# A change to a kernel

A Trainium2 kernel in raw Bass. Each change is traced through the code before it is run; then its result is given, and at the end why.

## The inputs

The reference program's inputs, by name, type and shape:

~~~text
L0_attn_hidden_states: float32 [8, 256, 256]
L0_attn_in_proj_w: float32 [4640, 256]
L0_attn_z_bias: float32 [256]
L0_attn_conv_w: float32 [4352, 4]
L0_attn_conv_b: float32 [4352]
L0_attn_D: float32 [32]
L0_attn_out_proj_w: float32 [256, 256]
L0_attn_norm1_w: float32 [256]
L0_attn_norm2_w: float32 [256]
L0_attn_gate_w: float32 [1024, 256]
L0_attn_up_w: float32 [1024, 256]
L0_attn_down_w: float32 [256, 1024]
L0_ffn_W: float32 [256, 256]
L0_ffn_gate_w: float32 [8, 256]
L0_ffn_A: float32 [8, 16, 256]
L0_ffn_B: float32 [8, 256, 16]
L1_attn_Wq: float32 [256, 256]
L1_attn_bq: float32 [256]
L1_attn_Wk: float32 [256, 256]
L1_attn_bk: float32 [256]
L1_attn_Wv: float32 [256, 256]
L1_attn_bv: float32 [256]
L1_attn_Wo: float32 [256, 256]
L1_attn_bo: float32 [256]
L1_ffn_router_w: float32 [64, 256]
L1_ffn_router_bias: float32 [64]
L1_ffn_gate_w: float32 [64, 64, 256]
L1_ffn_up_w: float32 [64, 64, 256]
L1_ffn_down_w: float32 [64, 256, 64]
L1_ffn_sh_gate_w: float32 [2, 256, 256]
L1_ffn_sh_up_w: float32 [2, 256, 256]
L1_ffn_sh_down_w: float32 [2, 256, 256]
~~~

## The kernel

This version passes the check below. Parts that the changes do not touch are left out, as marked.

~~~python
from contextlib import ExitStack
import concourse.bass as bass
from concourse import mybir
ALU = mybir.AluOpType
ACT = mybir.ActivationFunctionType
AX = mybir.AxisListType
F32 = mybir.dt.float32
BF16 = mybir.dt.bfloat16
U32 = mybir.dt.uint32
P = 128
D = 256
DC = D // P
SEQ = 256
TOKENS = 8 * SEQ
GROUP = 512
ROUNDS = TOKENS // GROUP
TILES = GROUP // P
# ... lines 18 to 26 left out
HALF = GROUP // 2
KEYS = P // 2
HKEYS = 32
TRI = 3 * P
# ... lines 31 to 37 left out
E1, TOPK, F1, CAP = 64, 4, 64, 32
SHF = 512
# ... lines 40 to 43 left out
EGROUPS = E1 // EG
class BankPlan:
# ... lines 46 to 49 left out
    def use(self, key, bank, r=0):
        if (key, r) in self.place:
            raise ValueError(f"{key} has its bank already")
        self.place[key, r] = (bank, self.count[bank])
        self.bank_of[key] = bank
        self.count[bank] += 1
    def __getitem__(self, key):
        return self.banks[self.bank_of[key]]
    def of(self, key, r):
        return self.banks[self.place[key, r][0]]
    def before(self, key, r):
        b, n = self.place[key, r]
        return self.drained_sems[b], self.base[b] + n + 1
    def full(self, key, r):
        b, n = self.place[key, r]
        return self.full_sems[b], self.base[b] + n + 1
    def drained(self, key, r):
        b, n = self.place[key, r]
        return self.drained_sems[b], self.base[b] + n + 2
    def fills(self, key, r=None):
        return self.full_sems[self.bank_of[key] if r is None else self.place[key, r][0]]
    def drains(self, key, r=None):
        return self.drained_sems[self.bank_of[key] if r is None else self.place[key, r][0]]
# ... lines 73 to 77 left out
def sandwich(nc, A, out):
    with ExitStack() as ctx:
# ... lines 80 to 92 left out
        full = [sem(f"bank_full{i}") for i in range(8)]
        drained = [sem(f"bank_drained{i}") for i in range(8)]
# ... lines 95 to 98 left out
        sh_dram = nc.dram_tensor("sh_dram", (TOKENS, D), F32, kind="Internal").ap()
# ... lines 100 to 117 left out
        w_out = sb("w_out", [P, DC, D])
# ... lines 119 to 123 left out
        att_rows = sb("att_rows", [P, 2, D])
        w_rt = sb("w_rt", [P, DC, E1])
        rt_bias = sb("rt_bias", [P, E1])
        w_sgu = sb("w_sgu", [P, DC, 2 * SHF])
        w_sdn = sb("w_sdn", [P, SHF // P, D])
# ... lines 129 to 131 left out
        uT = sb("uT", [P, DC, GROUP])
        uT_moe = sb("uT_moe", [P, DC, GROUP])
        h1 = sb("h1", [P, TILES, D])
        cstage = h1[:, :, :].rearrange("p (a t) d -> p a (t d)", a=2)
        x1 = sb("x1", [P, TILES, D])
        tmp = sb("tmp", [P, TILES, D])
        xf = sb("xf", [P, TILES, D])
# ... lines 139 to 151 left out
        xc = sb("xc", [P, DC, GROUP])
        sz = sb("sz", [P, DC, GROUP])
        yg = sb("yg", [P, DC, GROUP])
        x_pad = sb("x_pad", [P, TILES, QUADS * P + 32])
        bc = hf[:, 0:6, :].rearrange("p (s w) l -> p s w l", s=3)
        dec = sb("dec", [P, 6, TRI])
        turned_p = sb("turned_p", [P, 4, TRI])
# ... lines 159 to 169 left out
        nmax = sb("nmax", [P, 2, 2, P])
# ... lines 171 to 187 left out
        table = sb("table", [P, 3, EGROUPS])
# ... lines 189 to 211 left out
        prod = sz[:, :, :].rearrange("p a (b e) -> p (a b) e", e=E1).rearrange("p (t k) e -> p t k e", t=TILES)
        shared = dec[:, :, :].rearrange("p a b -> p (a b)")[:, 0:SHF // P * GROUP].rearrange("p (f n) -> p f n", n=GROUP)
        chosen = sb("chosen", [P, TILES, E1], BF16)
        before = sb("before", [P, TILES + 1, E1], BF16)
# ... lines 216 to 218 left out
        wts = sb("wts", [P, ROUNDS, TILES * TOPK])
        steps = [(p, b) for p in range(PAIRS - 2) for b in range(SEQS)] \
            + [(p, b) for b in range(SEQS) for p in (PAIRS - 2, PAIRS - 1)]
        step_of = {pb: g for g, pb in enumerate(steps)}
# ... lines 223 to 235 stand in the diff
        for j in range(2):
            plan.use(("T", "mix", j), 6 + j, -1)
        for r in range(ROUNDS):
# ... lines 239 to 260 left out
            for g, (p, b) in enumerate(steps):
# ... lines 262 to 266 left out
            if r > 0:
                plan.use(("SU", SHARED[0]), 1, r - 1)
            for j in range(2):
                plan.use(("T", "ffn", j), 2 + j, r)
            for f in range(FF // P):
# ... lines 272 to 285 stand in the diff
            for j in range(2):
                for c in range(DC):
# ... lines 288 to 336 left out
        CREDIT = 16
# ... lines 338 to 342 left out
        w_sem = {k: sem("in_" + k) for k in ("out", "ffn", "lora", "att", "moe")}
# ... lines 344 to 395 left out
        sh_out = sem("sh_out")
# ... lines 397 to 410 left out
        xg = [(xin, hn, xf, x1)[g // 4][:, g % 4, :] for g in range(EGROUPS)]
        xgT = [uT[:, i, :].rearrange("p (g k s) -> p g k s", g=2, k=DC) for i in range(2)]
        small = w_lora[:, :, :].rearrange("p k n -> p (k n)")
# ... lines 414 to 428 stand in the diff
                for home in (h1[:, :, :], hf[:, 6:8, :])]
        tail = BankPlan(banks, full, drained)
# ... lines 431 to 435 left out
            for g in (2 * p, 2 * p + 1):
                tail.use(("YO", g), 6 + g % 2)
# ... lines 438 to 443 stand in the diff
        sum_of = {i: sums[("SUM", i // 2)][:, i % 2 * D:(i % 2 + 1) * D] for i in range(TOKENS // P - 2)}
        sum_of[TOKENS // P - 2] = sums["lanes"][:, 0:D]
        sum_of[TOKENS // P - 1] = sums[("SUM", 0)][:, 0:D]
# ... lines 447 to 453 left out
        shx_in = [sem(f"shx_in{q}") for q in range(TOKENS // P // 4)]
# ... lines 455 to 473 left out
        def tail_sync(sp):
            sp.wait_ge(tidx_ready, 1)
            sp.wait_ge(top_ready.sem, top_ready.at(LAST, 1))
            sp.wait_ge(x3_out, 16 * ROUNDS + CREDIT)
# ... lines 478 to 483 stand in the diff
            for i in range(1, TOKENS // P, 2):
                load_results(sp, i)
# ... lines 486 to 489 left out
        def tail_tensor(pe):
            def turn(p):
# ... lines 492 to 499 left out
                mm.then_inc(tail.fills(("XG", p)), 1)
            def gate_up(p):
# ... lines 502 to 510 left out
                mm.then_inc(tail.fills(("GU", p)), 1)
            def turn_hidden(p):
                pe.wait_ge(*tail.drained(("GU", p), 0))
                pe.wait_ge(*tail.before(("HT", p), 0))
                pe.transpose(tail[("HT", p)][:, 0:P], eh[p % 2], ident[:, :]).then_inc(tail.fills(("HT", p)), 1)
            def down(p):
# ... lines 517 to 519 left out
                for e in range(EG):
                    rows = slice(CAP * e, CAP * (e + 1))
                    for i in range(2):
# ... lines 523 to 525 left out
                        if e == EG - 1:
                            mm.then_inc(tail.fills(("YO", 2 * p + i)), 1)
            turn(0)
            gate_up(0)
            for p in range(EPAIRS):
                if p + 1 < EPAIRS:
                    turn(p + 1)
                turn_hidden(p)
# ... lines 534 to 550 stand in the diff
            shared_rows(TOKENS // P - 2, True)
            for q, tiles in enumerate(sum_sets):
                for i in tiles:
                    acc = sum_of[i]
# ... lines 555 to 558 left out
                    for b in range(TOPK):
                        rows = slice(LANES * b, LANES * (b + 1))
                        mm = pe.matmul(acc[rows, :], stat[i // 8][:, i % 8, b, :], yk[i][:, b, :],
                                       start=False, stop=i == tiles[-1], skip_group_check=True)
                mm.then_inc(sum_done, 1)
        def tail_scalar(act, expert_exp):
            def turned_tokens(p):
                act.wait_ge(*tail.full(("XG", p), 0))
                act.activation(xgT[p % 2].rearrange("p g k s -> p (g k s)"), tail[("XG", p)][:, :], ACT.Copy)\
                    .then_inc(tail.drains(("XG", p)), 1)
            def gate(p):
                act.wait_ge(*tail.full(("GU", p), 0))
                act.activation(esg[p % 2], tail[("GU", p)][:, 0:2 * P].rearrange("p (g j) -> p g j", g=2)[:, :, 0:F1],
                               ACT.Silu).then_inc(e_silu.sem, 1)
            def turned_hidden(p):
                act.wait_ge(*tail.full(("HT", p), 0))
                act.activation(ehT[p % 2], tail[("HT", p)][:, 0:P], ACT.Copy).then_inc(tail.drains(("HT", p)), 1)
            turned_tokens(0)
            gate(0)
            for p in range(EPAIRS):
                if p + 1 < EPAIRS:
                    turned_tokens(p + 1)
                turned_hidden(p)
# ... lines 582 to 587 stand in the diff
                load_results(act, i)
            for q, tiles in enumerate(sum_sets[:-2]):
                act.wait_ge(shift2, q + 1)
# ... lines 591 to 595 left out
        def tail_pool(pool):
            def gather(g):
                if g == 12:
                    pool.wait_ge(x3_out, 16 * ROUNDS + CREDIT)
# ... lines 600 to 608 left out
            pool.wait_ge(xn_out, 16 * TOPK * ROUNDS + CREDIT)
# ... lines 610 to 626 left out
        def tail_vector(dve, shared_gate, take_shift, routed_chosen_logits, routed_top, routed_weights):
            def result_rows():
# ... lines 629 to 635 left out
                step(dve.scalar_tensor_tensor(row_f[:, :], table[:, 0, :], float(P * TOPK), table[:, 1, :],
                                              ALU.mult, ALU.add))
                step(dve.tensor_scalar(empty[:, :], table[:, 0, :], 0.0, float(NOWHERE), ALU.is_equal, ALU.mult))
                step(dve.scalar_tensor_tensor(row_f[:, :], table[:, 2, :], float(P), row_f[:, :], ALU.mult, ALU.add))
                dve.scalar_tensor_tensor(yidx[:, :], row_f[:, :], -float(P * TOPK), empty[:, :], ALU.add, ALU.add)\
                    .then_inc(yidx_ready, 1)
            def gate(p):
                dve.wait_ge(e_silu.sem, e_silu.at(0, p + 1))
                dve.tensor_tensor(eh[p % 2].rearrange("p (g f) -> p g f", g=2), esg[p % 2],
                                  tail[("GU", p)][:, 0:2 * P].rearrange("p (g j) -> p g j", g=2)[:, :, F1:P],
                                  ALU.mult).then_inc(tail.drains(("GU", p)), 1)
# ... lines 647 to 652 stand in the diff
                    dve.tensor_copy(yt[p % 4][:, i, :], tail[key][:, 0:D]).then_inc(tail.drains(key), 1)
            count = [0]
            def link2(ins):
# ... lines 656 to 658 left out
            def spread_weights(p):
                dve.tensor_tensor(spread[:, p * TILES:(p + 1) * TILES, :, :],
                                  wts[:, p, :].rearrange("p (t k) -> p t k", k=TOPK).unsqueeze(3)
# ... lines 662 to 667 stand in the diff
            for j in range(2):
                take_shift(j, 3).then_inc(x3_ready.sem, 1)
# ... lines 670 to 673 left out
            for g in range(2):
                shared_gate(g, 1, g, LAST)
# ... lines 676 to 678 left out
            for p in range(EPAIRS):
                if p + 1 < EPAIRS:
                    gate(p + 1)
                results(p)
                if p < LAST:
# ... lines 684 to 689 stand in the diff
                dve.tensor_tensor(stat[h], sums["lanes"][:, h * n * TOPK:(h + 1) * n * TOPK]
# ... lines 691 to 696 stand in the diff
                for i in tiles:
                    if len(tiles) == 1:
                        link2(dve.tensor_scalar(ot[i], sum_of[i], mv[:, i % TILES, 0:1], rs[:, i % TILES:i % TILES + 1],
                                                ALU.subtract, ALU.mult))
                        dve.tensor_tensor(ot[i], ot[i], shx[i][:, 1, :], ALU.add).then_inc(out_ready, 1)
                        continue
                    dve.wait_ge(based, i + 1)
                    dve.scalar_tensor_tensor(ot[i], sum_of[i], rs[:, i % TILES:i % TILES + 1],
                                             bases[i % len(bases)], ALU.mult, ALU.add).then_inc(out_ready, 1)
            for q, tiles in enumerate(sum_sets):
# ... lines 707 to 723 left out
        def tok(r, n=GROUP, o=0):
            return slice(r * GROUP + o, r * GROUP + o + n)
        @block.sync
        def _(sp):
            for b in drained:
                sp.sem_inc(b, 1)
            for free in (x3_out, sh_out, xn_out):
                sp.sem_inc(free, CREDIT)
            sp.dma_start(xin[:, :, :], A["x"][0:GROUP, :].rearrange("(t p) d -> p t d", p=P)).then_inc(x_in, 16)
# ... lines 733 to 743 left out
            def load_weights(g):
                if g == 1:
                    sp.dma_start(w_out[:, :, :], A["w_out"]).then_inc(w_sem["out"], 16)
# ... lines 747 to 756 left out
                if g == 11:
                    sp.dma_start(att_rows[:, :, :], A["att_rows"].broadcast_to([P, 2, D])).then_inc(w_sem["att"], 16)
                    sp.dma_start(w_rt[:, :, :], A["w_rt"]).then_inc(w_sem["moe"], 16)
                    sp.dma_start(rt_bias[:, :], A["rt_bias"].broadcast_to([P, E1])).then_inc(w_sem["moe"], 16)
                if g == 13:
                    sp.dma_start(w_sgu[:, :, :], A["w_sgu"]).then_inc(w_sem["moe"], 16)
                    sp.dma_start(w_sdn[:, :, :], A["w_sdn"]).then_inc(w_sem["moe"], 16)
            def fill_results(n):
                sp.dma_start(y_dram[n * GROUP:(n + 1) * GROUP, :].rearrange("(t p) d -> p t d", p=P),
                             xf[:, :, :]).then_inc(zero_filled, 16)
            def broadcast_rows(r):
# ... lines 768 to 774 left out
                if r > 1:
                    sp.wait_ge(sh_out, 16 * (r - 1) + CREDIT)
                    settle(sp)
                for g in range(2 * PAIRS):
                    p, b = steps[g]
                    h = head_of(p, 0)
                    if g == 3 and r > 0:
                        store_rows(r - 1)
                        sp.wait_ge(x3_out, 16 * r + CREDIT)
# ... lines 784 to 795 left out
                if r == 0:
                    sp.dma_start(xn_dram[0:P, :], xf[:, 0, :]).then_inc(zero_filled, 16)
            def store_rows(r):
                sp.wait_ge(u_ready.sem, u_ready.at(r, 8))
                settle(sp)
                lanes = xn_dram[tok(r, GROUP, P), :].rearrange("(t j b) d -> b j t d", j=LANES, b=TOPK)
                for b in range(TOPK):
                    sp.dma_start(lanes[b], xf[LANES * b:LANES * (b + 1), :, :]).then_inc(xn_out, 16)
                sp.wait_ge(x3_ready.sem, x3_ready.at(r, 2))
                settle(sp)
# ... lines 806 to 816 stand in the diff
                sp.wait_ge(zero_filled, ZERO_FILL)
                settle(sp)
                sp.dma_start(xf[:, :, :], A["x"][tok(r + 1), :]
                             .rearrange("(t p) d -> p t d", p=P)).then_inc(x_ahead, 16)
            def next_x(r):
                sp.wait_ge(x_free.sem, x_free.at(r, 2))
                settle(sp)
                sp.dma_start(xin[:, :, :], A["x"][tok(r + 1), :]
# ... lines 825 to 848 left out
        def transposes(pe, stage, n, src, j, r):
# ... lines 850 to 859 left out
            mm.then_inc(plan.fills(key, r), 1)
        def transposes_by_chunks(pe, stage, n, src, j, r):
            pe.wait_ge(u_ready.sem, u_ready.at(r, 2 * n - 1 + j))
            for c in range(DC):
# ... lines 864 to 868 left out
                mm.then_inc(plan.fills(key, r), 1)
        def linear(pe, key, w, cols, r):
# ... lines 871 to 874 left out
            mm.then_inc(plan.fills(key), 1)
        def first_linears(pe, stage, parts, r, turned_round):
            for j in range(2):
                pe.wait_ge(*plan.drained(("T", stage, j), turned_round))
                tokens = slice(j * HALF, (j + 1) * HALF)
                for key, w, cols in parts:
# ... lines 881 to 886 left out
                    if j == 1:
                        mm.then_inc(plan.fills(key), 1)
# ... lines 889 to 901 left out
        def _(pe):
# ... lines 903 to 916 left out
            def multiply_zeros(key, n, r):
                pe.wait_ge(*plan.before(key, r))
                for i in range(n):
                    mm = pe.matmul(plan.of(key, r)[:, :], zeros_bf[:, :], zeros_wide, start=True, stop=True)
# ... lines 921 to 926 stand in the diff
                pe.wait_ge(*plan.before(key, d))
# ... lines 928 to 934 stand in the diff
                for j in range(2):
                    pe.wait_ge(*plan.drained(("T", "moe", j), d))
                pe.wait_ge(*plan.before("R", d))
                for t in range(TILES):
                    for k in range(DC):
                        mm = pe.matmul(plan.of("R", d)[:, t * E1:(t + 1) * E1], uT_moe[:, k, t * P:(t + 1) * P],
                                       w_rt[:, k, :], start=k == 0, stop=k == DC - 1)
                mm.then_inc(plan.fills("R", d), 1)
            def shared_up(g, j, d):
                shared_hidden(g, j, d, ("SU",))
            def shared_hidden(g, j, d, names=("SG", "SU")):
                for name, o in (("SG", 2 * g * P), ("SU", SHF + 2 * g * P)):
                    if name not in names:
                        continue
                    key = (name, (g, j))
                    pe.wait_ge(*plan.before(key, d))
                    for i in range(2):
# ... lines 952 to 958 stand in the diff
                key = ("SD", j)
                if tiles[0] == 0:
                    for g in range(SHF // P // 2):
                        pe.wait_ge(*plan.drained(("SU", (g, j)), d))
                    pe.wait_ge(*plan.before(key, d))
                for i in tiles:
                    t = 2 * j + i
                    for f in range(SHF // P):
                        mm = pe.matmul(plan.of(key, d)[:, i * D:(i + 1) * D], shared[:, f, t * P:(t + 1) * P],
                                       w_sdn[:, f, :], start=f == 0, stop=f == SHF // P - 1)
                if tiles[-1] == 1:
                    mm.then_inc(plan.fills(key, d), 1)
            def positions(d):
# ... lines 972 to 978 left out
                mm.then_inc(plan.fills("pos"), 1)
            def last_positions(j):
# ... lines 981 to 990 left out
                mm.then_inc(plan.fills(key, LAST), 1)
            def add_to_table(d):
                pe.wait_ge(*plan.before("table", d))
# ... lines 994 to 1002 left out
                mm.then_inc(plan.fills("table"), 1)
# ... lines 1004 to 1008 left out
            for r in range(ROUNDS):
# ... lines 1010 to 1048 left out
                def add_y(p, b):
                    pe.wait_ge(*plan.drained(("CB", p, b), r))
                    ns = [2 * step_of[i, b] + e for i in (p - 1, p) for e in range(2)]
                    for i in range(2):
                        for n in ns:
# ... lines 1054 to 1061 left out
                            else:
                                pe.matmul(y[:, o + P:o + SEQ], x_block(2 * b + 1, q, hq),
                                          s[:, SEQ:TRI], start=False, stop=True,
                                          skip_group_check=True).then_inc(y_added.sem, 1)
# ... lines 1066 to 1099 left out
                                    pe.wait_ge(w_sem["moe"], 64)
# ... lines 1101 to 1114 left out
                def project_out(c, j):
                    for i in range(2):
                        t = 2 * j + i
                        mm = pe.matmul(plan[("O", j)][:, i * D:(i + 1) * D], yg[:, c, t * P:(t + 1) * P],
                                       w_out[:, c, :], start=c == 0 and i == 0, stop=c == DC - 1,
                                       skip_group_check=True)
                    if c == DC - 1:
                        mm.then_inc(plan.fills(("O", j)), 1)
# ... lines 1123 to 1146 left out
                for j in range(2):
# ... lines 1148 to 1155 left out
                    mm.then_inc(plan.fills(("F", j)), 1)
                pe.wait_ge(w_sem["lora"], 32)
                for j in range(2):
# ... lines 1159 to 1166 left out
                    for k in range(DC):
                        pe.wait_ge(*plan.drained(("T", "lora", j, k), r))
                        for t in (2 * j, 2 * j + 1):
                            if k == 0:
                                pe.wait_ge(*plan.before(("L", t), r))
                            mm = pe.matmul(plan[("L", t)][:, 0:LW], uT[:, k, t * P:(t + 1) * P],
# ... lines 1173 to 1179 stand in the diff
                    for t in (2 * j, 2 * j + 1):
                        pe.wait_ge(*plan.before(("LT", t), r))
                        pe.transpose(plan[("LT", t)][:, 0:P], hw[:, t, :], ident[:, :])\
                            .then_inc(plan.fills(("LT", t)), 1)
                    for t in (2 * j, 2 * j + 1):
                        pe.wait_ge(*plan.drained(("LT", t), r))
                        pe.matmul(plan[("L", t)][:, 0:D], hwT[:, t * P:(t + 1) * P], w_lb[:, :],
                                  start=False, stop=True, skip_group_check=True).then_inc(lora_added.sem, 1)
                    if r == 0:
# ... lines 1189 to 1195 stand in the diff
                    key, cols = (name, c, j), slice(j * HALF, (j + 1) * HALF)
                    pe.wait_ge(*plan.before(key, r))
                    for k in range(DC):
                        mm = pe.matmul(plan.of(key, r)[:, cols], w_att[:, k, "QK".index(name), c * P:(c + 1) * P],
                                       uT[:, k, cols], start=k == 0, stop=k == DC - 1)
                    mm.then_inc(plan.fills(key), 1)
                transposes_by_chunks(pe, "att", 3, u, 0, r)
                for k in range(DC):
                    pe.wait_ge(*plan.drained(("T", "att", 0, k), r))
                    for c in range(DC):
                        for name in "QK":
# ... lines 1207 to 1212 left out
                            if k == DC - 1:
                                mm.then_inc(plan.fills(key, r), 1)
                def values(j):
# ... lines 1216 to 1221 left out
                    mm.then_inc(plan.fills(("V", j)), 1)
                def scores(n, k):
# ... lines 1224 to 1239 left out
                    def part_of_scores(i, part):
                        h, rows = heads[i]
                        qh, kh = qT[e][rows, c, o:o + SEQ], kT[e][rows, c, o:o + SEQ]
                        if part == 0:
                            return pe.matmul(S[:, i, 0:P], qh[:, 0:P], kh[:, 0:P], start=False, stop=False,
                                             skip_group_check=True)
                        return pe.matmul(S[:, i, P:TRI], qh[:, P:SEQ], kh[:, 0:SEQ], start=False, stop=True,
                                         skip_group_check=True)
                    def part_of_turned(x, part):
                        h, rows = heads_t[x]
                        ST = plan.of(("ST", k, x), r)
                        qh, kh = qT[et][rows, ct, ot:ot + SEQ], kT[et][rows, ct, ot:ot + SEQ]
                        if part == 0:
                            pe.wait_ge(*plan.before(("ST", k, x), r))
                            pe.matmul(diagonals_apart(ST), kh[:, 0:P], qh[:, 0:SEQ], start=True, stop=False,
                                      skip_group_check=True)
                        else:
                            pe.matmul(ST[:, P:SEQ], kh[:, P:SEQ], qh[:, P:SEQ], start=False, stop=True,
                                      skip_group_check=True).then_inc(plan.fills(("ST", k, x), r), 1)
# ... lines 1259 to 1272 left out
                def add_o(four, parts=(0, 1)):
# ... lines 1274 to 1277 left out
                    for i in parts:
                        for k in (2 * four, 2 * four + 1):
                            b, c, e, heads = of_pair(k)
                            for x, (h, rows) in enumerate(heads):
# ... lines 1282 to 1287 left out
                                else:
                                    mm = pe.matmul(o[:, P:SEQ], v, probs[:, P:SEQ], start=False, stop=True,
                                                   skip_group_check=True)
# ... lines 1291 to 1374 left out
        def _(act):
            act.wait_ge(consts_in, 160)
            def turned(stage, j, r, scale=None):
                key = ("T", stage, j)
# ... lines 1379 to 1385 stand in the diff
                        ins = act.activation(uT[:, c, cols], plan.of(key, r)[:, c * HALF:(c + 1) * HALF],
                                             ACT.Copy, scale=chan[:, c, scale:scale + 1])
                ins.then_inc(plan.drains(key, r), 1)
            def turned_by_chunks(stage, j, r):
                for c in range(DC):
                    key = ("T", stage, j, c)
                    act.wait_ge(*plan.full(key, r))
                    act.activation(uT[:, c, j * HALF:(j + 1) * HALF], plan.of(key, r)[:, 0:HALF], ACT.Copy)\
                        .then_inc(plan.drains(key, r), 1)
# ... lines 1395 to 1401 left out
            def gated(gk, uk, i, r, d):
# ... lines 1403 to 1408 left out
                act.activation(sg[:, i % 2, :], plan.of((gk, f), d)[:, :], ACT.Silu)\
                    .then_inc(plan.drains((gk, f), d), 1)
            def shared_sum(j, d):
                key = ("SD", j)
                act.wait_ge(*plan.full(key, d))
                act.activation(tmp[:, H[j], :], plan.of(key, d)[:, :]
                               .rearrange("p (t d) -> p t d", t=2), ACT.Copy).then_inc(plan.drains(key, d), 1)
# ... lines 1416 to 1424 left out
            for r in range(ROUNDS):
# ... lines 1426 to 1496 left out
                if r > 1:
                    act.wait_ge(sh_out, 16 * (r - 1) + CREDIT)
# ... lines 1499 to 1520 left out
                for j in range(2):
# ... lines 1522 to 1524 left out
                    for t in (2 * j, 2 * j + 1):
                        act.wait_ge(*plan.full(("LT", t), r))
                        act.activation(hwT[:, t * P:(t + 1) * P], plan[("LT", t)][:, 0:P],
                                       ACT.Copy).then_inc(plan.drains(("LT", t)), 1)
                if r > 0:
                    shared_sum(0, r - 1)
                def keep_queries_or_keys(name, c, j):
                    key, cols = (name, c, j), slice(j * HALF, (j + 1) * HALF)
                    act.wait_ge(*plan.full(key, r))
                    for e in range(2):
                        if name == "Q":
                            ins = act.activation(qT[e][:, c, cols], plan.of(key, r)[:, cols], ACT.Identity,
                                                 bias=qbias[:, c, e:e + 1], scale=parity[:, 6 + e:7 + e])
                        else:
                            ins = act.activation(kT[e][:, c, cols], plan.of(key, r)[:, cols], ACT.Identity,
# ... lines 1540 to 1546 stand in the diff
                        keep_queries_or_keys(name, c, 0)
                turned("att", 1, r)
                keep_queries_or_keys("Q", 0, 1)
                for k in range(APAIRS):
                    if k >= 6:
                        act.wait_ge(*plan.full(("OT", (k - 6) // 2), r))
                    for x in range(2):
                        act.wait_ge(*plan.full(("ST", k, x), r))
                        act.activation(prT[k % 6][:, x, :], plan.of(("ST", k, x), r)[:, 0:TRI], ACT.Exp)\
                            .then_inc(plan.drains(("ST", k, x), r), 1)
# ... lines 1557 to 1563 left out
            def shared_silu(g, j):
                act.wait_ge(*plan.full(("SG", (g, j)), LAST))
                if j == 1:
                    act.wait_ge(*plan.drained(("SU", (g, 0)), LAST))
                act.activation(sg[:, g, :], plan.of(("SG", (g, j)), LAST)[:, :], ACT.Silu)\
                    .then_inc(plan.drains(("SG", (g, j)), LAST), 1)
            def kept_logits(j):
                key = ("R", j)
                act.wait_ge(ids_ready, j + 1)
                act.activation(lgt[:, H[j], :], plan.of(key, LAST)[:, 0:2 * E1].rearrange("p (t e) -> p t e", t=2),
                               ACT.Copy).then_inc(plan.drains(key, LAST), 1)
# ... lines 1575 to 1584 left out
        def _(pool):
# ... lines 1586 to 1594 left out
            pool.memset(table[:, :, :], 0.0).then_inc(pads_zero, 1)
# ... lines 1596 to 1600 left out
            pool.memset(xf[:, :, :], 0.0).then_inc(pads_zero, 1)
            pool.memset(nmax[:, :, :, :], 0.0).then_inc(pads_zero, 1)
# ... lines 1603 to 1700 left out
        def _(dve):
# ... lines 1702 to 1798 left out
            def shared_gate(g, j, sg_at, d):
                dve.wait_ge(*plan.drained(("SG", (g, j)), d))
                key = ("SU", (g, j))
                dve.wait_ge(*plan.full(key, d))
                dve.tensor_tensor(
                    shared[:, 2 * g:2 * g + 2, j * HALF:(j + 1) * HALF],
                    sg[:, sg_at, :].rearrange("p (f n) -> p f n", f=2),
                    plan.of(key, d)[:, :].rearrange("p (f n) -> p f n", f=2), ALU.mult).then_inc(plan.drains(key, d), 1)
# ... lines 1807 to 1930 left out
            for r in range(ROUNDS):
# ... lines 1932 to 1987 left out
                def output(c, cols, added):
# ... lines 1989 to 1991 left out
                    if cols.stop == GROUP:
                        ins.then_inc(plan.drains(("Y", c)), 1)
# ... lines 1994 to 2011 left out
                for g in range(2 * PAIRS):
# ... lines 2013 to 2025 left out
                    dve.tensor_tensor(sc[g % 4], dec[:, d:d + 2, :], both_cb[g % 2][:, :, 0:TRI],
                                      ALU.mult).then_inc(plan.drains(("CB", p, b)), 1)
# ... lines 2028 to 2034 left out
                for j in range(2):
                    dve.wait_ge(*plan.full(("O", j), r))
                    dve.tensor_tensor(half_of(h1, j), plan[("O", j)][:, :], half_of(hn, j), ALU.add)\
                        .then_inc(plan.drains(("O", j)), 1)
# ... lines 2039 to 2044 left out
                def gate(f, sg_at):
                    dve.wait_ge(*plan.drained(("G", f), r))
                    dve.wait_ge(*plan.full(("U", f), r))
                    dve.tensor_tensor(hf[:, f, :], sg[:, sg_at, :], plan[("U", f)][:, :], ALU.mult)\
                        .then_inc(plan.drains(("U", f)), 1)
                if r > 0:
# ... lines 2051 to 2057 stand in the diff
                        gate(f, i % 2)
                    if r > 0 and i == 0:
                        routed_experts(ALL, r - 1)
# ... lines 2061 to 2079 left out
                for j in range(2):
                    dve.wait_ge(*plan.full(("F", j), r))
                    dve.tensor_tensor(half_of(h1, j), plan[("F", j)][:, :], half_of(h1, j), ALU.add)\
                        .then_inc(plan.drains(("F", j)), 1)
# ... lines 2084 to 2092 left out
                    norm(tiles(x1, H[j]), u, H[j]).then_inc(u_ready.sem, 1)
# ... lines 2094 to 2129 left out
                def low_rank_sum(j):
                    answered()
                    for t in (2 * j, 2 * j + 1):
                        dve.scalar_tensor_tensor(x1[:, t, :], plan[("L", t)][:, 0:D], rs[:, t:t + 1], x1[:, t, :],
                                                 ALU.mult, ALU.add).then_inc(plan.drains(("L", t)), 1)
                    for t in (2 * j, 2 * j + 1):
                        dve.wait_ge(*plan.drained(("L", t), r))
                    add_shift(j)
                    moments(tiles(x1, H[j]), H[j])
                    ask(mv[:, H[j], 1], H[j])
# ... lines 2140 to 2147 stand in the diff
                answered()
                normed(tiles(x1, H[0]), u, H[0]).then_inc(u_ready.sem, 1)
                row_moments(H[1])
# ... lines 2151 to 2155 left out
                normed(tiles(x1, H[1]), u, H[1]).then_inc(u_ready.sem, 1)
                by_head = att_rows[:, 0, :].rearrange("p (h d) -> p h d", d=DK)
                def keep_values(j):
# ... lines 2159 to 2163 left out
                    ins.then_inc(plan.drains(("V", j)), 1)
                def attended(j):
                    dve.wait_ge(*plan.full(("W", j), r))
                    dve.tensor_tensor(h1[:, H[j], :],
                                      plan[("W", j)][:, :].rearrange("p (t d) -> p t d", t=2),
                                      att_rows[:, 1, :].unsqueeze(1).broadcast_to([P, 2, D]),
                                      ALU.add).then_inc(plan.drains(("W", j)), 1)
# ... lines 2171 to 2181 left out
                def routed_norm(j):
                    answered()
                    if j == 0:
                        dve.wait_ge(zero_filled, ZERO_FILL)
                        dve.wait_ge(xn_out, r * 16 * TOPK + CREDIT)
                    normed(tiles(x1, H[j]), xf, H[j]).then_inc(u_ready.sem, 1)
                def maxima(n):
# ... lines 2189 to 2195 left out
                    ins.then_inc(plan.drains(("S", n)), 1)
                def keep_maxima(q):
# ... lines 2198 to 2203 left out
                    ins.then_inc(plan.drains(("NM", q)), 1)
# ... lines 2205 to 2361 left out
~~~

## The check

Each version is built for the chip and then run in the instruction-level simulator with its race detector on. The run must end, and the outputs must be finite and agree with the reference within bounds. A version can fail by a data race, a semaphore race, a deadlock, NaN or inf, wrong values, a read of memory that it has not written, or a refusal by the build. The simulator fills memory that was never written with NaN and refuses most reads of bytes that still belong to an earlier tile.

## Change 1, to the kernel above

~~~diff
--- before.py
+++ after.py
@@ -223,13 +223,17 @@
         uses = [(p, b, e) for p, b in steps for e in range(2)]
         LAST = ROUNDS - 1
         SHARED = [(0, 0), (1, 0), (0, 1), (1, 1)]
+        def shared_in(r):
+            return SHARED if r < LAST else SHARED[:2]
+        def shared_halves(r):
+            return range(2) if r < LAST else range(1)
         def ffn_steps(r):
             if r == 0:
                 return [("G", "U", f) for f in range(FF // P)]
             keys = [("SG", "SU", SHARED[0])]
             for f in range(FF // P):
                 keys.append(("G", "U", f))
-                if f in (2, 5, 6):
+                if f in (2, 5, 6)[:len(shared_in(r)) - 1]:
                     keys.append(("SG", "SU", SHARED[1 + (2, 5, 6).index(f)]))
             return keys
         plan = BankPlan(banks, full, drained)
@@ -272,14 +276,16 @@
                 plan.use(("G", f), 4 + f % 2, r)
                 plan.use(("U", f), f % 2, r)
             if r > 0:
-                for n, gj in enumerate(SHARED[1:]):
+                for n, gj in enumerate(shared_in(r)[1:]):
                     plan.use(("SG", gj), 6, r - 1)
                     if gj == SHARED[3]:
                         plan.use("table", 7, r - 1)
                     plan.use(("SU", gj), 7, r - 1)
                     if n == 0:
                         plan.use("pos", 6, r - 1)
-                for j in range(2):
+                if r == LAST:
+                    plan.use("table", 7, r - 1)
+                for j in shared_halves(r):
                     plan.use(("SD", j), 6 + j, r - 1)
             for j in range(2):
                 plan.use(("F", j), 2 + j, r)
@@ -414,15 +420,19 @@
         esg = [small[:, i * P:(i + 1) * P].rearrange("p (g f) -> p g f", g=2) for i in range(2)]
         eh = [small[:, (2 + i) * P:(3 + i) * P] for i in range(2)]
         ehT = [small[:, (4 + i) * P:(5 + i) * P] for i in range(2)]
-        yt = [u[:, 2 * i:2 * i + 2, :] for i in range(2)] \
-            + [uT_moe[:, i, :].rearrange("p (g d) -> p g d", g=2) for i in range(2)]
+        yt = [u[:, 2 * i:2 * i + 2, :] for i in range(2)] + [tmp[:, 2 * i:2 * i + 2, :] for i in range(2)]
         yk = [ew[i].rearrange("p (b d) -> p b d", b=TOPK) for i in range(TOKENS // P)]
         assert len(yk) <= 3 * (EPAIRS - 2)
         shx = [piece.rearrange("p (a d) -> p a d", a=2)
-               for home in (dec[:, :, :], turned_p[:, :, :], xc[:, :, :], sz[:, :, :], yg[:, :, :], w_sgu[:, :, :])
+               for home in (dec[:, :, :], turned_p[:, :, :], xc[:, :, :], sz[:, :, :], yg[:, :, :], w_out[:, :, :],
+                            att_rows[:, :, :], nmax[:, :, :, :].rearrange("p a i q -> p a (i q)"))
                for piece in pieces(home, 2 * D)]
         ot = [home[:, s, :] for home in (tmp, xin, xf, x1) for s in range(4)]
         bases = [hn[:, s, :] for s in range(4)]
+        late_sg = xf[:, :, :].rearrange("p t d -> p (t d)").rearrange("p (g n) -> p g n", g=2)
+        late_shared = x1
+        LATE, LATE_SET = LAST - 1, ((LAST - 1) * TILES + 2) // 2
+        late_tiles = (2 * LATE_SET, 2 * LATE_SET + 1)
         lane_mask, lane_block = w_lb[:, 0:LANES], w_lb[:, LANES:LANES + TOPK]
         spread = hf[:, 0:4, :].rearrange("p f n -> p (f n)").rearrange("p (t k j) -> p t k j", k=TOPK, j=LANES)
         stat = [home.rearrange("p a b -> p (a b)").rearrange("p (t b j) -> p t b j", b=TOPK, j=LANES)
@@ -438,6 +448,9 @@
         sums = BankPlan(banks, full, drained)
         sums.base = [n + m for n, m in zip(tail.base, tail.count)]
         sums.use("lanes", 4)
+        for g in range(2):
+            sums.use(("SG", g), g)
+            sums.use(("SU", g), 2 + g)
         sum_sets = [(2 * q, 2 * q + 1) for q in range(TOKENS // P // 2 - 1)] + [(i,) for i in (TOKENS // P - 2, TOKENS // P - 1)]
         for q in range(len(sum_sets) - 2):
             sums.use(("SUM", q), (0, 1, 2, 3, 6, 7, 5)[q])
@@ -478,6 +491,8 @@
             sp.wait_ge(sh_out, 16 * ROUNDS + CREDIT)
             for i in range(TOKENS // P):
                 for n, sums_dram in enumerate((sh_dram, x3_dram)):
+                    if n == 0 and i in late_tiles:
+                        continue
                     sp.dma_start(shx[i][:, n, :], sums_dram[i * P:(i + 1) * P, :]).then_inc(shx_in[i // 4], 16)
             for s in range(4):
                 sp.wait_ge(y_out[s], 16 * EGROUPS // 4)
@@ -534,17 +549,38 @@
                 if p + 1 < EPAIRS:
                     gate_up(p + 1)
                 down(p)
+            def late_hidden(g):
+                for name, o in (("SG", 2 * g * P), ("SU", SHF + 2 * g * P)):
+                    pe.wait_ge(*sums.before((name, g), 0))
+                    for i in range(2):
+                        for k in range(DC):
+                            mm = pe.matmul(sums[(name, g)][:, i * HALF:(i + 1) * HALF],
+                                           w_sgu[:, k, o + i * P:o + (i + 1) * P], uT_moe[:, k, HALF:GROUP],
+                                           start=k == 0, stop=k == DC - 1)
+                    mm.then_inc(sums.fills((name, g)), 1)
+            def late_down():
+                for g in range(2):
+                    pe.wait_ge(*sums.drained(("SU", g), 0))
+                for i in range(2):
+                    for f in range(SHF // P):
+                        pe.matmul(sum_of[late_tiles[i]], late_shared[:, f, i * P:(i + 1) * P], w_sdn[:, f, :],
+                                  start=i == 0 and f == 0, stop=False, skip_group_check=True)
+            late_hidden(0)
             pe.wait_ge(spread_ready, ROUNDS)
             pe.wait_ge(*sums.before("lanes", 0))
             for t in range(TOKENS // P):
                 mm = pe.matmul(sums["lanes"][:, t * TOPK:(t + 1) * TOPK],
                                spread[:, t, :, :].rearrange("p k j -> p (k j)"), lane_block, start=True, stop=True)
             mm.then_inc(sums.fills("lanes"), 1)
+            late_hidden(1)
             def shared_rows(i, first):
-                pe.wait_ge(shx_in[i // 4], 128)
+                pe.wait_ge(shx_in[i // 4], 16 * (8 - 2 * (i // 4 == late_tiles[0] // 4)))
                 pe.matmul(sum_of[i], ident[:, :], shx[i][:, 0, :], start=first, stop=False, skip_group_check=True)
-            for q in (0, 1, 2, 3, 6, 4, 5):
+            for q in (0, 1, 2, 3, 6, 4, LATE_SET):
                 pe.wait_ge(*sums.before(("SUM", q), 0))
+                if q == LATE_SET:
+                    late_down()
+                    continue
                 for i in sum_sets[q]:
                     shared_rows(i, i == sum_sets[q][0])
             pe.wait_ge(stat_ready, 2)
@@ -582,6 +618,9 @@
                 if p + 1 < EPAIRS:
                     gate(p + 1)
             expert_exp(LAST)
+            for g in range(2):
+                act.wait_ge(*sums.full(("SG", g), 0))
+                act.activation(late_sg[:, g, :], sums[("SG", g)][:, :], ACT.Silu).then_inc(sums.drains(("SG", g)), 1)
             for s in range(4):
                 act.wait_ge(y_out[s], 16 * EGROUPS // 4)
             for i in range(0, TOKENS // P, 2):
@@ -647,6 +686,8 @@
             def results(p):
                 if p >= 4:
                     dve.wait_ge(y_out[p % 4], 32 * (p // 4))
+                if p == 2:
+                    dve.wait_ge(sh_out, 16 * ROUNDS + CREDIT)
                 for i in range(2):
                     key = ("YO", 2 * p + i)
                     dve.wait_ge(*tail.full(key, 0))
@@ -662,6 +703,13 @@
                                   .broadcast_to([P, TILES, TOPK, LANES]),
                                   lane_mask.unsqueeze(1).unsqueeze(1)
                                   .broadcast_to([P, TILES, TOPK, LANES]), ALU.mult).then_inc(spread_ready, 1)
+            def late_gate(g):
+                dve.wait_ge(*sums.drained(("SG", g), 0))
+                dve.wait_ge(*sums.full(("SU", g), 0))
+                dve.tensor_tensor(late_shared[:, 2 * g:2 * g + 2, :],
+                                  late_sg[:, g, :].rearrange("p (f n) -> p f n", f=2),
+                                  sums[("SU", g)][:, :].rearrange("p (f n) -> p f n", f=2), ALU.mult)\
+                                      .then_inc(sums.drains(("SU", g)), 1)
             result_rows()
             for g in range(2):
                 shared_gate(g, 0, g, LAST)
@@ -684,6 +732,7 @@
                     spread_weights(p)
             routed_weights(LAST)
             spread_weights(LAST)
+            late_gate(0)
             dve.wait_ge(*sums.full("lanes", 0))
             for h in range(2):
                 n = TOKENS // P // 2
@@ -691,6 +740,8 @@
                                   .rearrange("p (t b) -> p t b", b=TOPK).unsqueeze(3).broadcast_to([P, n, TOPK, LANES]),
                                   lane_mask.unsqueeze(1).unsqueeze(1).broadcast_to([P, n, TOPK, LANES]),
                                   ALU.mult).then_inc(stat_ready, 1)
+                if h == 0:
+                    late_gate(1)
             def finish(q):
                 tiles = sum_sets[q]
                 dve.wait_ge(rstd2, q + 1)
@@ -806,11 +857,12 @@
                 sp.dma_start(x3_dram[tok(r), :].rearrange("(t p) d -> p t d", p=P),
                              x1[:, :, :]).then_inc(x3_out, 16)
             def store_shared(r):
-                for j in range(2):
+                halves = shared_halves(r + 1)
+                for j in halves:
                     sp.wait_ge(*plan.drained(("SD", j), r))
                     settle(sp)
-                sp.dma_start(sh_dram[tok(r), :].rearrange("(t p) d -> p t d", p=P),
-                             tmp[:, :, :]).then_inc(sh_out, 16)
+                sp.dma_start(sh_dram[tok(r, HALF * len(halves)), :].rearrange("(t p) d -> p t d", p=P),
+                             tmp[:, 0:2 * len(halves), :]).then_inc(sh_out, 16)
             def ahead_x(r):
                 sp.wait_ge(xn_out, 16 * TOPK * r + CREDIT)
                 settle(sp)
@@ -921,6 +973,8 @@
                     if i == n - 2:
                         mm.then_inc(plan.fills(key, r), 1)
                 mm.then_inc(plan.drains(key, r), 1)
+            def turned_of(d):
+                return uT_moe if d < LAST else uT
             def route(j, d):
                 key = ("R", j)
                 pe.wait_ge(*plan.drained(("T", "moe", j), d))
@@ -928,7 +982,7 @@
                 for i in range(2):
                     t = 2 * j + i
                     for k in range(DC):
-                        mm = pe.matmul(plan.of(key, d)[:, i * E1:(i + 1) * E1], uT_moe[:, k, t * P:(t + 1) * P],
+                        mm = pe.matmul(plan.of(key, d)[:, i * E1:(i + 1) * E1], turned_of(d)[:, k, t * P:(t + 1) * P],
                                        w_rt[:, k, :], start=k == 0, stop=k == DC - 1)
                 mm.then_inc(plan.fills(key, d), 1)
             def route_all(d):
@@ -952,7 +1006,7 @@
                         for k in range(DC):
                             mm = pe.matmul(plan.of(key, d)[:, i * HALF:(i + 1) * HALF],
                                            w_sgu[:, k, o + i * P:o + (i + 1) * P],
-                                           uT_moe[:, k, j * HALF:(j + 1) * HALF],
+                                           turned_of(d)[:, k, j * HALF:(j + 1) * HALF],
                                            start=k == 0, stop=k == DC - 1)
                     mm.then_inc(plan.fills(key, d), 1)
             def shared_down(j, d, tiles=(0, 1)):
@@ -1173,7 +1227,7 @@
                                            w_lora[:, k, :], start=k == 0, stop=k == DC - 1)
                             if k == DC - 1:
                                 mm.then_inc(plan.fills(("L", t)), 1)
-                    if r > 0 and j == 0:
+                    if 0 < r < LAST and j == 0:
                         shared_up(1, 1, r - 1)
                 for j in range(2):
                     pe.wait_ge(hw_ready.sem, hw_ready.at(r, j + 1))
@@ -1189,7 +1243,7 @@
                         multiply_zeros(("zeros_lora", 1 + j), (5, 16)[j], r)
                     if r > 0 and j == 0:
                         shared_down(0, r - 1, (1,))
-                    if r > 0 and j == 1:
+                    if 0 < r < LAST and j == 1:
                         shared_down(1, r - 1)
                 pe.wait_ge(w_sem["att"], 32)
                 def queries_or_keys(name, c, j):
@@ -1379,7 +1433,7 @@
                 act.wait_ge(*plan.full(key, r))
                 cols = slice(j * HALF, (j + 1) * HALF)
                 if scale is None:
-                    ins = act.activation((uT_moe if stage == "moe" else uT)[:, :, cols], plan.of(key, r)[:, :]
+                    ins = act.activation((uT_moe if stage == "moe" and r < LAST else uT)[:, :, cols], plan.of(key, r)[:, :]
                                          .rearrange("p (c n) -> p c n", c=DC), ACT.Copy)
                 else:
                     for c in range(DC):
@@ -1540,7 +1594,7 @@
                                                  bias=kbias[:, c, e:e + 1], scale=parity[:, 4 + e:5 + e])
                     ins.then_inc(plan.drains(key), 1)
                 turned_by_chunks("att", 0, r)
-                if r > 0:
+                if 0 < r < LAST:
                     shared_sum(1, r - 1)
                 for c in range(DC):
                     for name in "QK":
@@ -2051,7 +2105,7 @@
                     routed_logits_all(r - 1)
                 for i, (gk, uk, f) in enumerate(ffn_steps(r)):
                     if gk == "SG" and f == SHARED[3]:
-                        late_gate = i % 2
+                        late_at = i % 2
                     elif gk == "SG":
                         shared_gate(*f, i % 2, r - 1)
                     else:
@@ -2140,8 +2194,8 @@
                 dve.wait_ge(lora_added.sem, lora_added.at(r, 2))
                 moments(low_rank_rows(0), H[0])
                 ask(mv[:, H[0], 1], H[0])
-                if r > 0:
-                    shared_gate(*SHARED[3], late_gate, r - 1)
+                if 0 < r < LAST:
+                    shared_gate(*SHARED[3], late_at, r - 1)
                 low_rank_sum(0)
                 dve.wait_ge(lora_added.sem, lora_added.at(r, 4))
                 row_stats(low_rank_rows(1), H[1])
~~~

### Trace

1. The hunks, in order:
 - `shared_in`, `shared_halves`, `ffn_steps`: in round LAST=3 only the shared halves (0,0) and (1,0) of round 2 run.
 - Bank plan: in round 3 bank 6 takes SG(1,0), pos and SD0, and bank 7 takes SU(1,0) and table.
 - Tail buffers: `yt[2:4]` move to tmp; shx gains w_out, att_rows and nmax and loses w_sgu; late_sg=xf, late_shared=x1.
 - `sums`: SG on banks 0,1 and SU on banks 2,3.
 - `tail_sync` skips two loads.
 - PE gains `late_hidden` and `late_down`, ACT a Silu, DVE `late_gate` and a `sh_out` wait.
 - `store_shared` stores only `shared_halves(r + 1)`.
 - `turned_of`: round 3 goes through uT.
 - Guards `0 < r < LAST`; `late_gate` is renamed `late_at` in the round loop.

2. Constants. GROUP=512, ROUNDS=4, TILES=4, LAST=3. LATE=2, LATE_SET=(2*4+2)//2=5, late_tiles=(10,11). `sum_sets[5]` is (10,11), on bank 7. Round 2 half 1 covers tokens 1280 to 1535, which are tiles 10 and 11. The indices agree.

3. Does the round-3 plan match issue order? `ffn_steps(3)` keeps only f==2, giving SHARED[1]=(1,0). The SU of SHARED[0] is planned separately, on bank 1. The use `plan.use("table", 7, r - 1)` moves behind SU(1,0), since SHARED[3] is no longer met. The PE lines that call `add_to_table` in that round are left out. The banks' order is consistent with the skipped `shared_up(1, 1)` and `shared_down(1)`, both guarded by `0 < r < LAST`. ACT's `shared_sum(1, r-1)` and DVE's last gate carry the same guard, so no wait for the missing fill is visible.

4. Is uT_moe intact for the late work? ACT's `turned` writes uT_moe only for `r < LAST`, so round 2's columns stay. Round 3 writes uT, and `route` and `shared_hidden` read uT through `turned_of(d)`. In the tail, `xgT` overwrites uT: ACT does so after `tail.full(("XG", p), 0)`, set by a PE matmul. The Trainium skill's TensorE page says matmuls complete in program order, so earlier PE reads of uT are done wherever round 3's hidden matmuls precede `turn(0)`; that call site is left out. `yt` no longer uses uT_moe.

5. Piece count for shx, 512 elements each: dec 2304 gives 4, turned_p 1536 gives 3, xc, sz and yg give 2 each (13 so far), then w_out, att_rows and nmax at 512 give 1 each. Total 16, for indices 0 to 15. The loads wait on `x3_out` of all rounds, after the last layer uses of w_out and att_rows.

6. Semaphore shx_in[2] serves tiles 8 to 11: 8 loads less the 2 skipped is 6, so 96. The wait is `16 * (8 - 2 * True)` = 96, and 128 for the other groups. It matches.

7. Late banks. `late_hidden(0)` fills bank 0 (SG0) and 2 (SU0); ACT drains SG0 and DVE drains SU0. `late_hidden(1)` uses 1 and 3 likewise. SUM0 to SUM3 wait for those drains through `before`. DVE order: `spread_weights(LAST)`, `late_gate(0)`, the lanes wait, stat half 0, `late_gate(1)`. PE order: `late_hidden(0)`, spread_ready, lanes, `late_hidden(1)`. DVE's wait for SU0 is met before PE's lanes; PE's SUM3 wait is met by `late_gate(1)`, which needs only the lanes fill and SU1. ACT's two Silus stand before its y_out waits. No cycle results.

8. Buffers of the late work. xf and x1 hold gathered groups 8 to 15, last read by `turn(7)`, which precedes `late_hidden(0)` on PE; ACT's write follows the SG fill. ot[8..15] are rewritten only after sum_done, which follows `late_down` on PE. In `late_down`, `start=i == 0 and f == 0` clears bank 7's bits once; columns 256 to 511 of tile 11 then overwrite and accumulate correctly. The operands are [128,128] by [128,256], legal.

9. Is tmp free for yt[2]? `if p == 2` waits `sh_out` at 16*4+16=80, so every counted store of tmp has left. ot[0..3] in tmp are written after the y loads.

10. `store_shared`, by hand. r=0: `shared_halves(1)` is range(2), rows 0 to 511. r=1: `shared_halves(2)`, range(2). r=2: `shared_halves(3)`; 3 < 3 is false, so range(1): rows 1024 to 1279, tiles 8 and 9. That is intended, since 10 and 11 come late. r=3: `shared_halves(4)`; 4 < 3 is also false, so range(1): only rows 1536 to 1791, tiles 12 and 13.

11. Is r=3 ever passed? The call sites are left out. The final waits require `16 * ROUNDS + CREDIT` on sh_out, four increments of 16 above the credit; one DMA per `store_shared` call gives 16, and rounds 0 to 2 give only three. The printed function is the only visible producer besides the credit, so the fourth points to `store_shared(3)`. A separate unseen store cannot be ruled out.

12. Who else writes tiles 14 and 15 of sh_dram? `shared_gate(g, 1, g, LAST)` on DVE and `shared_silu(g, j)` on ACT still compute half 1 of round 3 in full, and its sum lands in tmp under `shared_sum`. No printed line sends tmp[:, 2:4] of that round to DRAM. `late_tiles` covers only 10 and 11, so nothing replaces it.

13. Who reads them? `tail_sync` loads `sh_dram[i * P:(i + 1) * P, :]` for every i except 10 and 11, so for i=14 it reads rows 1792 to 1919, an Internal tensor never written there. `shared_rows(TOKENS // P - 2, True)` multiplies shx[14][:,0,:] by ident into the lanes bank. NaN from unwritten memory is thus read by the load for i=14 on every schedule.

14. A side effect: with halves=range(1) the r=3 store no longer waits for SD1 of round 3, so sh_out no longer proves that PE has finished reading `shared` in dec before shx[0..3] are loaded. Other waits (tidx_ready, top_ready) may order it; their producers are partly left out, so this is only possible.

15. Weighing: the bank plan, late chain, shx counts and buffer moves close. The fault that stands is `r < LAST` evaluated at r=4 for the final store, leaving half of round 3's shared rows unwritten. Given the sh_out count it is met on every schedule and shows as NaN; the race in step 14 ranks behind it. The forecast is NaN, with the reservation of the unseen call.

Verdict before the run: it produces NaN or inf (chance of passing: 36 in 100).

### Result

The version failed with a data race.

~~~text
RaceCondition: Single-core race (core 0)
WRITE(dec) without proper synchronization with prior op READ(dec) which is PE instruction #4274, but this WRITE is only synchronized with PE instructions through #4273. The current op is SDMA packets on HWDGE queue of SP (qSPDynamicHW) engines 0,1,2,3,4,5,6,7,8,9,10,11,12,13,14,15 (#242 on engine 0).
Prior Instruction I-6516 :  PE Matmult wait:S[bank_drained5]>=102 out=[dt.float32@bank4_5_set+512:[[1024, 128], [1, 256]]] in=[dt.float32@w_sdn_set:[[1024, 128], [1, 256]], dt.float32@dec_set+256:[[2304, 128], [1, 128]]] start_tensor_calc=True stop_tensor_calc=False tile_size=(128, 128) tile_position=(0, 0) 
Current Instruction I-612 :  SP DMACopy out=[dt.float32@dec_set+256:[[2304, 128], [1, 256]]] in=[dt.float32@x3_dram_set:[[256, 128], [1, 256]]] queue=qSPDynamicHW mode=Copy oob_is_err=True cce_op=AluOpType.bypass single_packet=False ant_dge_precooked=True  update:S[shx_in0]+=16
~~~

## Trying a fix

Steps 10 and 14 found this: `store_shared(3)` evaluates `shared_halves(4)` as `range(1)`, skipping the wait on SD1. PE #4274 reads `dec+256`, which DMA #242 overwrites with `shx[0][:, 1, :]`. Mending `shared_halves` also restores the rows of tiles 14 and 15.

~~~diff
--- before.py
+++ after.py
@@ -227,5 +227,5 @@
             return SHARED if r < LAST else SHARED[:2]
         def shared_halves(r):
-            return range(2) if r < LAST else range(1)
+            return range(2) if r != LAST else range(1)
         def ffn_steps(r):
             if r == 0:
~~~

Only argument LAST now gives one half, so the store of round 3 waits for both SD drains and sends all four tiles. The final `sh_out` wait then orders every PE read of `shared` before the loads into `dec`. Semaphore counts and bank uses stay the same. The main risk is a fault in the late buffers, or a wait on `shx_in` in left-out lines, that this race hid; the printed chain closes, so a pass is likely. Chance of passing: 82 in 100.

The patched version passed the check.

The pass confirms that round 3's restored SD1 wait closes the race on `dec`; the patched version was not run on a chip. The patch cures the fault and gives up nothing of the change, since argument LAST still yields one half. The cause's "overwrites with `shx[0][:, 1, :]`" is wrong: that view is the destination, and the data comes from `x3_dram`. No run tested the restored rows alone. The call `store_shared(LAST)` stands in left-out lines. The `sh_out` count of step 11 points to it, and both the cause and the patch rest on it.

## Why change 1 failed

The deciding rule is in the message: a write must be ordered after the earlier read of the same bytes. `shared` and `shx[0..3]` are views of `dec`. Before the change, `store_shared` waited for both SD drains in every round, so SP's `sh_out` wait at 80 covered both. The Trainium skill's overview calls unsynchronised concurrent access to one memory a real hazard, so a chip could corrupt what SD1 reads. It would also lack rows 1792 to 2047 (not run).

The trace in hindsight. Step 14 had the real fault but called it "only possible", and step 15 ranked NaN first. Step 14 named the missing SD1 wait and `dec`, but did not set the loads beside the reads. Load i=0, n=1 covers elements 256 to 511, exactly the t=2 and t=3 columns of f=0 that SD1 reads. No printed wait in `tail_sync` names SD1.

The order also decides which fault comes first. The racing load into `dec` is the loop's second, while the unwritten `sh_dram` rows are not loaded until i=14. Step 15 compared certainty and not this order.

Steps 10 to 13 remain sound as a second fault, from the same expression. It was not reached in the failing run, and the patched version does not have it, since it stores all of round 3.

Step 7 says that `late_gate(1)` needs only the lanes fill and SU1. It also waits for ACT's drain of SG1, though this makes no cycle.

Step 9 answers for `yt[2]` and leaves out `yt[3]`. In the failing version `sh_out` at 80 says nothing of ACT's `shared_sum(1, LAST)` writing `tmp[:, H[1], :]`, which `yt[3]` reuses. The place of that sum in ACT's program is left out, so other waits may order it, and the message reports no race there. The restored wait covers it in any case.

To carry over. When a helper with a last-round exception is called with `r + 1`, evaluate it one past the last round, and list the waits as well as the data that the shorter loop drops. Then check whether buffers reused afterwards relied on those waits, and at which load the first reuse falls.
